# A change to a kernel

A Trainium2 kernel in raw Bass for eight cores. Each change is traced through the code before it is run; then its result is given, and at the end why.

## The inputs

The reference program's inputs, by name, type and shape, before any split over the cores:

~~~text
x: float32 [4, 512, 256]
ctx_1024: float32 [4, 1601, 256]
L0_attn_Wq: float32 [256, 256]
L0_attn_Wk: float32 [256, 256]
L0_attn_Wv: float32 [256, 256]
L0_attn_conv_q: float32 [256, 4]
L0_attn_conv_k: float32 [256, 4]
L0_attn_conv_v: float32 [256, 4]
L0_attn_Wb: float32 [256, 4]
L0_attn_fir_s: float32 [256, 3]
L0_attn_fir_m: float32 [256, 15]
L0_attn_fir_l: float32 [256, 64]
L0_attn_gW1: float32 [5376, 512]
L0_attn_gb1: float32 [512]
L0_attn_gW2: float32 [512, 20]
L0_attn_gb2: float32 [20]
L0_attn_log_tau: float32 [4]
L0_attn_eps_logit: float32 [4, 5]
L0_attn_norm_w: float32 [64]
L0_attn_Wo: float32 [256, 256]
L0_xattn_Wk: float32 [256, 256]
L0_xattn_Wv: float32 [256, 256]
L0_xattn_bv: float32 [256]
L0_xattn_Wq: float32 [256, 256]
L0_xattn_bq: float32 [256]
L0_xattn_Wo: float32 [256, 256]
L0_xattn_bo: float32 [256]
L0_ffn_w_gate: int32 [768, 256]
L0_ffn_w_up: int32 [768, 256]
L0_ffn_w_down: int32 [256, 768]
~~~

## The kernel

This version passes the check below. Parts that the changes do not touch are left out, as marked.

~~~python
from contextlib import ExitStack
import concourse.bass as bass
from concourse import mybir
F32 = mybir.dt.float32
I32 = mybir.dt.int32
ALU = mybir.AluOpType
ACT = mybir.ActivationFunctionType
AX = mybir.AxisListType
P = 128
CORES = 8
NB, L, D, H = 4, 512, 256, 4
DV = D // H
CT = D // P
W, Q = L, L // 2
OWN = W - Q
TW, TQ = W // P, Q // P
C = 64
G = P // C
C2, C4 = C // 2, C // 4
NQ = P // C2
TH = TW * H
STEPS = W // C
OWN_STEP = OWN // C
OWN_STEPS = STEPS - OWN_STEP
CONV_K = 4
FIRS = (3, 15, 64)
NF = len(FIRS)
FB = 8
BLK = Q // FB
WIN = 80
WPB = 4
NWIN = CT * BLK // WPB
NPATH = 5
DELTA, VALUE = 3, 4
NSTAT = 4
HF = 2 * D
HM = HF // P
ROWS = 8
W1_SLOTS = 2
W1_ADDS = 7
S_CTX = 1601
KV = [min(P, S_CTX - P * i) for i in range(-(-S_CTX // P))]
HID = 768
# ... lines 44 to 50 stand in the diff
FILL = {"statistics": 4, "turned statistics": 1, "mixture": 8, "x1": 2}
def sl(buf, p0, n, off, *dims):
    pitch = buf.ap[0][0]
    return bass.AP(buf.tensor, buf.offset + p0 * pitch + off, [[pitch, n]] + [[s, c] for s, c in dims])
# ... lines 55 to 58 left out
CONSTS = P + C + 5
CONV, GB1, GB2, TAU, EPS, NORM, BQ, BV = 0, 24, 28, 48, 52, 72, 73, 75
PARAMS = 77
def build(nc, a, out):
    with ExitStack() as ctx:
        arena = ctx.enter_context(nc.sbuf_tensor("arena", [P, WORDS], F32))
        psum = ctx.enter_context(nc.psum_tensor("psum", [P, 8, 512], F32))
# ... lines 66 to 69 left out
        def new(n, at=None):
# ... lines 71 to 75 left out
        def bank(i, p0, n, off, *dims):
            return sl(psv, p0, n, 512 * i + off, *dims)
        consts, expand, par = new(CONSTS), new(NPATH * P), new(PARAMS)
# ... lines 79 to 83 left out
        r2q, rq, eye2 = new(TQ * H), new(TQ * H), new(C)
        tau_t, tau_inv, eps_p, eps_keep = new(4 * H), new(H), new(H * NPATH), new(H)
        st = new(TQ * P)
        lg, pr, mx, sm, ms, rms = new(TQ * H * NPATH), new(TQ * H * NPATH), new(TQ * H), new(TQ * H), new(TQ * H), new(TQ * H)
# ... lines 88 to 91 left out
        bv_rep, w1_s = new(CT * P), new(HF)
        w1_part, w2_sb = new(NPATH * HF), new(HM * H * NPATH)
        PT, PH = H * NPATH * DV, NPATH * DV
        paths = new(TQ * PT)
        xT = new(CT * W)
        def path(t, first, count):
            tiles = range(TQ) if t is None else (t,)
            return sl(paths, 0, P, tiles[0] * PT + first * DV, (PH, len(tiles) * H), (DV, count), (1, DV))
# ... lines 100 to 106 stand in the diff
        PW = len(KV) * P
        p_sb, pT = new(TQ * PW, A), new(len(KV) * Q, A + TQ * PW)
        assert A + TQ * PW + len(KV) * Q <= top[0]
        B = top[0]
# ... lines 111 to 114 left out
        uw = new(TW * H * 2 * DV)
# ... lines 116 to 120 left out
        t32_sum, m1_next = (y_v[:, i * TH * C2:(i + 1) * TH * C2] for i in range(2))
# ... lines 122 to 124 left out
        hT = new(HM * Q, B + 3072)
# ... lines 126 to 131 left out
        w1_x, b_vo, bo_row = new(CT * HF), new(D), new(D)
# ... lines 133 to 142 left out
        warm, tap_diag = new(2 * P), new(CONV_K * P)
        warm_set, s_x = sem("warm_set"), [sem(f"x{c}_loaded") for c in range(CT)]
        s_wk, s_wv, s_wq = sem("wk_loaded"), sem("wv_loaded"), sem("wq_loaded")
        s_par, s_const, s_wb, s_expand = sem("params_loaded"), sem("consts_loaded"), sem("wbeta_loaded"), sem("expand_loaded")
        par_dve, par_act = sem("par_dve"), sem("par_act")
# ... lines 148 to 150 left out
        q_tap, q_conv, q_silu, q_squared, qss_mm, rq_step, rq_rooted = (
# ... lines 152 to 154 left out
        k_turned, k_kept, v_turned, v_own, kb_ready, vb_ready = (
# ... lines 156 to 158 left out
        fir_mm, fir_act, fir_dve, fir_sent = sem("fir_mm"), sem("fir_act"), sem("fir_dve"), sem("fir_sent")
        v_kept, v_conv_mm = sem("v_kept"), sem("v_conv_mm")
        made = sem("made")
        SCRATCH_SET, ZEROS_SET, ST_SET, DIAGS, EYE2_MADE = 1, 2, 3, 3 + CONV_K, 4 + CONV_K
# ... lines 163 to 166 left out
        m1n_mm, m1n_kept, m2n_mm, u_all_ready = sem("m1n_mm"), sem("m1n_kept"), sem("m2n_mm"), sem("u_all_ready")
        local_mm, loc_ready = sem("local_mm"), sem("loc_ready")
        uw_mm, uw_act, uw_dve = sem("uw_mm"), sem("uw_act"), sem("uw_dve")
        trans_mm, trans_ready, chain_mm, state_ready = sem("trans_mm"), sem("trans_ready"), sem("chain_mm"), sem("state_ready")
        q_less_mm, q_less_ready, o_local_mm, o_mm, o_ready = (
            sem("q_less_mm"), sem("q_less_ready"), sem("o_local_mm"), sem("o_mm"), sem("o_ready"))
        w1_in = [sem(f"w1_in{i}") for i in range(NPATH)]
        w1_add, w1x_in, w2_in, w1s_mm, w1s_ready = (
# ... lines 175 to 181 stand in the diff
            sem("mix_step"), sem("mixed"), sem("mix_sq"), sem("mix_ss"), sem("mix_root"), sem("mix_inv"), sem("mix_done"))
        on_mm, on_kept = sem("on_mm"), sem("on_kept")
        wo_in, wo_scaled, wo_mm, x_own_in = sem("wo_in"), sem("wo_scaled"), sem("wo_mm"), sem("x_own_in")
# ... lines 185 to 199 left out
        PGROUPS = [(4 * g, min(4, len(KV) - 4 * g)) for g in range(-(-len(KV) // 4))]
# ... lines 201 to 204 left out
        def p_views(n):
            t, g = divmod(n, NP)
            g0, count = PGROUPS[g]
# ... lines 208 to 214 left out
        def conv_y(n):
            proj, ct, size, _ = conv_parts(n)
            return (y_k, y_v, y_q)[proj][:, ct * size:(ct + 1) * size]
        def conv_dst(n):
            proj, ct, size, _ = conv_parts(n)
            return (kT, vT, qT)[proj][:, ct * size:(ct + 1) * size]
        def conv_w(n, k):
            proj, ct, _, _ = conv_parts(n)
# ... lines 223 to 230 left out
        def send_fir(queue, t):
            n = BLK // TQ
            for h in range(H):
                queue.dma_start(sl(paths, 0, P, t * PT + h * PH, (1, NF * DV)),
                                sl(fir, BLK * h + n * t, n, 0, (NF * DV, FB), (1, NF * DV))).then_inc(fir_sent, 16)
        def load_w1(queue, p):
# ... lines 237 to 263 stand in the diff
            load_w1(sp, 0)
            sp.dma_start(expand, a["expand"]).then_inc(s_expand, 16)
            load_w1(sp, 1)
            def load_taps(ct):
                n = P * FB * NF
                sp.dma_start(sl(taps, 0, WIN, ct * n, (1, n)), a["taps"][:, ct * n:(ct + 1) * n]).then_inc(taps_in, 16)
            load_taps(0)
            load_taps(1)
            sp.wait_ge(m2_mm, 1)
            sp.wait_ge(w1_add, W1_ADDS)
            load_w1(sp, 2)
            sp.wait_ge(w1_add, 2 * W1_ADDS)
# ... lines 276 to 278 left out
            sp.wait_ge(w1_add, 3 * W1_ADDS)
# ... lines 280 to 349 left out
        def _(act):
# ... lines 351 to 354 left out
            def load_table(function):
                i = next(tables)
                act.activation(scratch[:, i:i + 1], scratch[:, 0:1], function)
# ... lines 358 to 380 left out
            act.activation(eps_p, par[:, EPS:EPS + H * NPATH], ACT.Tanh, scale=0.5).then_inc(par_act, 1)
            act.wait_ge(projected, 4)
            act.activation(conv_y(3), bank(PROJ_BANK[3], 0, P, 0, (1, W)), ACT.Copy).then_inc(v_kept, 1)
            def keep_win(w):
                ct, b = divmod(w, NWIN // CT)
                act.wait_ge(win_mm, w + 1)
                act.activation(sl(win, 0, WIN, ct * P * BLK + b * WPB, (BLK, P), (1, WPB)),
                               bank(WIN_BANK[w % 2], 0, WIN, 0, (1, P), (P, WPB)), ACT.Copy).then_inc(win_kept, 1)
            act.wait_ge(v_conv_mm, 1)
            act.activation(conv_dst(3), bank(PROJ_BANK[3], 0, P, 0, (1, W)), ACT.Silu).then_inc(silu_done, 1)
            for n in (4, 5):
                act.wait_ge(projected, n + 1)
                act.activation(conv_y(n), q_src(n, 0), ACT.Copy, scale=conv_w(n, CONV_K - 1)).then_inc(q_tap, 1)
            for i in range(2):
                act.wait_ge(k_turned, i + 1)
                act.activation(k_tok[:, i * 2 * D:(i + 1) * 2 * D], bank(4 + i, 0, P, 0, (1, 2 * D)), ACT.Copy).then_inc(k_kept, 1)
# ... lines 397 to 424 stand in the diff
            def keep_fir(u):
                act.wait_ge(fir_mm, u + 1)
                src, dst = fir_views(u)
# ... lines 428 to 461 stand in the diff
            act.activation(pr, lg, ACT.Exp).then_inc(exp_done, 1)
            load_table(ACT.Sqrt)
            for i, w in enumerate((w_qk, w_vo)):
                act.wait_ge(fold_mm, i + 1)
                act.activation(w, bank(6 + i, 0, P, 0, (1, 512)), ACT.Copy).then_inc(fold_kept, 1)
            act.wait_ge(fold_mm, 3)
            act.activation(bqk, bank(5, 0, P, 0, (1, CT)), ACT.Copy).then_inc(fold_kept, 1)
            def square_mix(t):
                act.wait_ge(mixed, t + 1)
                act.activation(sq_mix[:, t * D:(t + 1) * D], mix[:, t * D:(t + 1) * D], ACT.Square).then_inc(mix_sq, 1)
# ... lines 472 to 483 left out
            def keep_qk(t):
                act.wait_ge(qk_mm, t + 1)
                for ct in range(CT):
                    act.activation(qk[:, ct * Q + t * P:ct * Q + (t + 1) * P], bank(QK_BANK[t], 0, P, ct * P, (1, P)), ACT.Identity,
                                   bias=bqk[:, ct:ct + 1]).then_inc(qk_kept, 1)
# ... lines 489 to 537 left out
            for n in range(TQ * FT):
# ... lines 539 to 543 left out
                act.activation(sl(sg, 0, P, n % SG * P, (1, P)), bank(FFN_BANK[n], 0, P, 0, (1, P)), ACT.Silu).then_inc(silu_g, 1)
            load_table(ACT.Sqrt)
            for t in range(TQ):
                root_ln(2 * TQ + t)
        @block.tensor
        def _(pe):
# ... lines 550 to 555 stand in the diff
                proj, ct, size, before = conv_parts(n)
                pe.wait_ge((s_wk, s_wv, s_wq)[proj], 16)
# ... lines 558 to 619 left out
            def windows(count):
                for w in range(done_win[0], done_win[0] + count):
                    ct, b = divmod(w, NWIN // CT)
# ... lines 623 to 625 left out
                        pe.wait_ge(silu_done, 4)
                    if w >= 2:
# ... lines 628 to 633 stand in the diff
                    last.then_inc(win_mm, 1)
                done_win[0] += count
            done_fir = [0]
            HALF = FCH // 2
            def filters(halves):
                for i in range(done_fir[0], done_fir[0] + halves):
                    u, half = divmod(i, 2)
                    if i == 0:
                        pe.wait_ge(win_kept, NWIN)
# ... lines 643 to 650 stand in the diff
                            last = pe.matmul(bank(FIR_BANK[u], BLK * h, BLK, j * FB * NF, (1, FB * NF)),
                                             sl(win, 0, WIN, c * BLK, (1, BLK)), sl(taps, 0, WIN, c * FB * NF, (1, FB * NF)),
                                             start=True, stop=True, skip_group_check=True)
# ... lines 654 to 661 stand in the diff
                last = pe.matmul(bank(4, C2 * q, C2, th * C4, (1, C4)), sl(a32, C2 * q, C2, th * C2, (1, C2)),
                                 sl(u32, C2 * q, C2, th * C2 + C4, (1, C4)), start=True, stop=True, skip_group_check=True)
# ... lines 664 to 667 left out
            for i in range(TH * NQ):
                th, q = divmod(i, NQ)
                last = pe.matmul(bank(4, C2 * q, C2, (TH + th) * C4, (1, C4)), sl(t32, C2 * q, C4, th * C2, (1, C2)),
                                 sl(m1, C2 * q, C4, th * C4, (1, C4)), start=True, stop=True, skip_group_check=True)
            last.then_inc(m2_mm, 1)
# ... lines 673 to 678 stand in the diff
                th, g = divmod(i, G)
                last = pe.matmul(bank(6, C * g, C2, th * C2, (1, C2)), sl(a_next, C * g + C2, C2, th * C2, (1, C2)),
# ... lines 681 to 686 stand in the diff
                th, g = divmod(i, G)
                last = pe.matmul(bank(4, C * g, C2, th * C2, (1, C2)), sl(t32_sum, C * g, C2, th * C2, (1, C2)),
                                 sl(m1_next, C * g, C2, th * C2, (1, C2)), start=True, stop=True, skip_group_check=True)
            last.then_inc(m2n_mm, 1)
            turn(vT, (2, 3), 7, v_turned)
            windows(NWIN - done_win[0])
# ... lines 693 to 701 left out
            def local_products(parity):
                pe.wait_ge(q_silu, 1)
                pe.wait_ge(win_kept, NWIN)
                pe.wait_ge(local_mm, parity)
                for h in range(parity, H, 2):
                    ct, p0 = by_head_pair(h)
                    for t in range(TQ):
                        for g in range(G):
                            last = pe.matmul(bank(5, C * g, C, (parity * TQ * CT + t * CT + ct) * C, (1, C)),
                                             sl(kT, p0, DV, ct * W + (TW - TQ + t) * P + g * C, (1, C)),
                                             sl(qT, p0, DV, ct * Q + t * P + g * C, (1, C)), start=True, stop=True,
                                             skip_group_check=True)
                last.then_inc(local_mm, 1)
            def states_within(t):
                pe.wait_ge(vb_ready, t // 2 + 1)
# ... lines 717 to 721 left out
                if t == 2:
                    pe.wait_ge(rq_step, 1)
                if t == 3:
                    pe.wait_ge(v_own, 1)
                for h in range(H):
# ... lines 727 to 741 stand in the diff
            pe.wait_ge(uw_act, 2)
            pe.wait_ge(uw_dve, 2)
            for n in range(1, STEPS - 1):
                t, r0 = chunk(n)
                i, at = trans_at(n)
                for h in range(H):
                    ct, p0 = by_head_pair(h)
                    last = pe.matmul(bank(i, p0, DV, at + ct * DV, (1, DV)), sl(uw, r0, C, uw_of(t, h, 1), (1, DV)),
                                     sl(k_tok, r0, C, t * D + h * DV, (1, DV)), start=True, stop=True, skip_group_check=True)
            last.then_inc(trans_mm, 1)
            for n in range(STEPS - 1):
                t, r0 = chunk(n)
                i, at = state_bank(n)
# ... lines 755 to 763 stand in the diff
                t, r0 = chunk(n)
                for h in range(H):
                    ct, p0 = by_head_pair(h)
                    last = pe.matmul(bank(4 + n % G, p0, DV, own_columns(n) + ct * C, (1, C)), sl(uw, r0, C, uw_of(t, h, 1), (1, DV)),
                                     sl(al_loc, r0, C, ((t - TW + TQ) * H + h) * C, (1, C)), start=True, stop=True,
                                     skip_group_check=True)
                return last
            def outputs_local(n):
                t, r0 = chunk(n)
                for h in range(H):
                    ct, _ = by_head_pair(h)
                    last = pe.matmul(bank(4 + h % 2, r0, C, 256 + own_columns(n) + ct * DV, (1, DV)),
                                     sl(al_loc, r0, C, ((t - TW + TQ) * H + h) * C, (1, C)), sl(uw, r0, C, uw_of(t, h, 0), (1, DV)),
                                     start=(n < OWN_STEP + G and ct == 0), stop=False, skip_group_check=True)
                return last
            def outputs_state(n):
                t, r0 = chunk(n)
                pe.wait_ge(state_ready, n)
                pe.wait_ge(o_local_mm, 1)
                for h in range(H):
                    ct, p0 = by_head_pair(h)
                    last = pe.matmul(bank(4 + h % 2, r0, C, 256 + own_columns(n) + ct * DV, (1, DV)),
                                     sl(qT, p0, DV, ct * Q + (n - OWN_STEP) * C, (1, C)), sl(state(n), p0, DV, ct * DV, (1, DV)),
                                     start=False, stop=True, skip_group_check=True)
                last.then_inc(o_mm, 1)
            def next_state(n):
                pe.wait_ge(state_ready, n)
                i, at = state_bank(n)
                for h in range(H):
                    ct, p0 = by_head_pair(h)
# ... lines 794 to 814 stand in the diff
                    m, k = divmod(i, CT)
                    if i == 0:
                        pe.wait_ge(w1x_in, 16)
                        pe.wait_ge(fir_act, FGROUPS // 2)
# ... lines 819 to 850 stand in the diff
            for t in range(TQ):
                last = pe.transpose(bank(7, 0, P, t * P, (1, P)), st[:, t * P:(t + 1) * P], ident)
            last.then_inc(st_mm, 1)
            keep_warm(6, FILL["turned statistics"])
# ... lines 855 to 861 stand in the diff
                pe.wait_ge(hid_act, m + 1)
                for t in range(TQ):
                    last = pe.matmul(bank(4, 0, P, t * H * NPATH, (1, H * NPATH)), hT[:, m * Q + t * P:m * Q + (t + 1) * P],
                                     sl(w2_sb, 0, P, m * H * NPATH, (1, H * NPATH)), start=(m == 0 and t == 0),
                                     stop=(m == HM - 1), skip_group_check=True)
            last.then_inc(lg_mm, 1)
            pe.wait_ge(fold_in, 64)
            def fold(i, x, y):
                for m in range(CT):
                    for k in range(CT):
                        last = pe.matmul(bank(6 + i, 0, P, m * D, (1, D)), sl(x, 0, P, k * D + m * P, (1, P)),
                                         sl(y, 0, P, k * D, (1, D)), start=(k == 0), stop=(k == CT - 1),
                                         skip_group_check=True)
# ... lines 875 to 998 left out
        def _(dve):
# ... lines 1000 to 1079 left out
            def scale_v(i):
                dve.wait_ge(v_turned, i + 1)
                dve.tensor_tensor(sl(vk, 0, P, uw_of(2 * i, 0, 0), (2 * DV, 2 * H), (1, DV)), bank((2, 7)[i], 0, P, 0, (DV, 2 * H), (1, DV)),
                                  sl(s1, 0, P, 2 * i * H, (1, 2 * H), (0, DV)), ALU.mult).then_inc(vb_ready, 1)
            def conv_q(n):
                first = 3 * (CONV_K - 2) + (n - 2 * CT) * (CONV_K - 2)
                dve.wait_ge(q_tap, n - 2 * CT + 1)
                for k in range(1, CONV_K):
                    if k > 1:
                        dve.wait_ge(tap_step, first + k - 1)
                    dve.scalar_tensor_tensor(out=conv_y(n), in0=q_src(n, k), scalar=conv_w(n, CONV_K - 1 - k), in1=conv_y(n),
                                             op0=ALU.mult, op1=ALU.add).then_inc(tap_step if k < CONV_K - 1 else q_conv, 1)
            def mask_local():
                dve.wait_ge(local_mm, 2)
                n = TQ * CT
                dve.tensor_tensor(sl(al_loc, 0, P, 0, (C, 2), (2 * C, n), (1, C)), bank(5, 0, P, 0, (n * C, 2), (C, n), (1, C)),
                                  sl(consts, 0, P, M_INCL, (0, 2), (0, n), (1, C)), ALU.mult).then_inc(loc_ready, 1)
            dve.wait_ge(m1_mm, 1)
            dve.tensor_copy(m1, bank(4, 0, P, 0, (1, TH * C4))).then_inc(m1_kept, 1)
            dve.wait_ge(next_mm, 1)
# ... lines 1100 to 1121 stand in the diff
            dve.wait_ge(s_step, 4)
# ... lines 1123 to 1129 stand in the diff
            dve.wait_ge(rq_step, 1)
            dve.reciprocal(r2q, r2q).then_inc(rq_step, 1)
            def keep_uw(t):
                dve.wait_ge(uw_mm, UW_ORDER.index(t) + 1)
                dve.tensor_copy(uw[:, t * 512:(t + 1) * 512], bank(4 + t, 0, P, 0, (1, 512))).then_inc(uw_dve, 1)
            def keep_fir(u):
                dve.wait_ge(fir_mm, u + 1)
                src, dst = fir_views(u)
                dve.tensor_copy(dst, src).then_inc(fir_dve, 1)
            keep_uw(2)
            keep_fir(1)
# ... lines 1141 to 1148 stand in the diff
                                  bank(i, 0, P, 0, (CT * DV, count // CT), (DV, CT), (1, DV)),
                                  sl(eye2, 0, P, 0, (0, count // CT), (0, CT), (1, DV)), ALU.add).then_inc(trans_ready, 1)
            def keep_state(n):
# ... lines 1152 to 1217 stand in the diff
            def by_tile(x, n):
                return sl(x, 0, P, 0, (n, TQ), (1, n))
            def both(x, n, first=0):
                return sl(x, 0, P, first, (0, TQ), (1, n))
            def each(x):
                return sl(x, 0, P, 0, (1, TQ * H), (0, NPATH))
            dve.wait_ge(lg_mm, 1)
            dve.tensor_tensor(by_tile(lg, H * NPATH), bank(4, 0, P, 0, (H * NPATH, TQ), (1, H * NPATH)), both(par, H * NPATH, GB2),
                              ALU.add).then_inc(gate_step, 1)
            dve.wait_ge(gate_step, 1)
            dve.tensor_reduce(mx, lg3, AX.X, ALU.max).then_inc(gate_step, 1)
            dve.wait_ge(gate_step, 2)
            dve.tensor_tensor(lg3, lg3, each(mx), ALU.subtract).then_inc(gate_step, 1)
            dve.wait_ge(gate_step, 3)
            dve.wait_ge(par_dve, 7)
            dve.tensor_tensor(sl(lg, 0, P, 0, (H * NPATH, TQ), (NPATH, H), (1, NPATH)),
                              sl(lg, 0, P, 0, (H * NPATH, TQ), (NPATH, H), (1, NPATH)),
                              sl(tau_inv, 0, P, 0, (0, TQ), (1, H), (0, NPATH)), ALU.mult).then_inc(gate_step, 1)
            dve.wait_ge(exp_done, 1)
            dve.tensor_reduce(sm, pr3, AX.X, ALU.add).then_inc(gate_step, 1)
# ... lines 1238 to 1240 left out
            dve.tensor_tensor(by_tile(mx, H), by_tile(mx, H), both(eps_keep, H), ALU.mult).then_inc(gate_step, 1)
            dve.wait_ge(gate_step, 7)
            dve.tensor_tensor(pr3, pr3, each(mx), ALU.mult).then_inc(gate_step, 1)
# ... lines 1244 to 1352 left out
    row, col = np.arange(P)[:, None], np.arange(C)[None, :]
# ... lines 1354 to 1361 left out
    row = np.arange(P)
    h, kind = row // 32, row // 8 % NSTAT
    expand = np.zeros((P, NPATH, P), np.float32)
# ... lines 1365 to 1412 left out
~~~

## The check

Each version is built for the chip and then run in the instruction-level simulator with its race detector on. The run must end, and the outputs must be finite and agree with the reference within bounds. A version can fail by a data race, a semaphore race, a deadlock, NaN or inf, wrong values, a read of memory that it has not written, or a refusal by the build. The simulator fills memory that was never written with NaN and refuses most reads of bytes that still belong to an earlier tile.

## Change 1, to the kernel above

~~~diff
--- before.py
+++ after.py
@@ -44,7 +44,8 @@
 FT = HID // P
 SG = 4
 L2_EPS, LN_EPS = 1e-6, 1e-5
-WARM = 5
+WARM = 6
+FILLED_WINDOWS = (2, 8, 12)
 WORDS = 53200
 FCH = 16
 FGROUPS = DV // FCH
@@ -100,7 +101,7 @@
         A = top[0]
         y_k, y_v, qT, y_q = new(CT * W), new(CT * W), new(CT * Q), new(CT * Q)
         kT, vT, k_tok, vk = new(CT * W), new(CT * W), new(CT * W), new(2 * CT * W)
-        sq_fir, sq_o, sq_v = y_k, vk[:, 0:512], vk[:, 512:1024]
+        sq_fir, sq_o, sq_v = y_k, vk[:, 0:512], y_v[:, 0:512]
         sq_fir = sl(y_k, 0, P, 0, (1, TQ * H * NF * DV))
         mix, sq_mix = kT[:, 0:512], kT[:, 512:1024]
         onT, statsT = vT[:, 0:CT * Q], vT[:, CT * Q:CT * Q + Q]
@@ -175,7 +176,7 @@
             sem("w1_add"), sem("w1x_in"), sem("w2_in"), sem("w1s_mm"), sem("w1s_ready"))
         sq_ready, stat_sum, sqrt_st, st_mm, statsT_ready = (
             sem("sq_ready"), sem("stat_sum"), sem("sqrt_st"), sem("st_mm"), sem("statsT_ready"))
-        SQ_V, SQ_FIR, SQ_O, ALL_SUMS = 1, 2, 3, 6 + 3 * TQ
+        SQ_V, SQ_FIR, SQ_O, ALL_SUMS = 1, 2, 2, 3 + 6 * TQ
         hid_mm, hid_act, lg_mm = sem("hid_mm"), sem("hid_act"), sem("lg_mm")
         gate_step, exp_done = sem("gate_step"), sem("exp_done")
         mix_step, mixed, mix_sq, mix_ss, mix_root, mix_inv, mix_done = (
@@ -237,27 +238,28 @@
             s = p % W1_SLOTS
             queue.dma_start(sl(w1_raw, 0, P, s * ROWS * HF, (1, ROWS * HF)),
                             dr(a["gW1"], (D + p * ROWS * P) * HF, (ROWS * HF, P), (1, ROWS * HF))).then_inc(w1_in[p], 16)
-        FIR_BANK, WIN_BANK = (3, 0, 1, 2), (5, 3)
+        FIR_BANK, WIN_BANK = (3, 0, 2, 3), (5, 3)
         def fir_views(u):
             return (bank(FIR_BANK[u], 0, P, 0, (1, FB), (FB, NF), (FB * NF, FCH)),
                     sl(fir, 0, P, u * FCH, (NF * DV, FB), (DV, NF), (1, FCH)))
         def state(n):
             return states[:, (n - 1) * CT * DV:n * CT * DV]
         def state_bank(n):
-            return 6 + n % G, n // G * CT * DV
+            return (6 + n % G, n // G * CT * DV) if n else (0, 0)
         def trans_at(n):
             return 4 + n % G, (n - 1) // 2 * CT * DV
         def uw_of(t, h, w):
             return t * H * 2 * DV + h * 2 * DV + w * DV
         UW_ORDER = (0, 2, 3, 1)
+        HID_BANK, W1S_BANK = (0, 2, 3, 1), 1
         ON_BANK, WO_BANK, X1T_BANK, QK_BANK = (0, 4), (1, 5), (2, 6), (3, 7)
         FFN_BANK = (0, 1, 2, 4, 5, 6, 0, 1, 2, 3, 4, 5)
         block = ctx.enter_context(nc.Block())
         @block.sync
         def _(sp):
+            sp.dma_start(par, a["params"]).then_inc(s_par, 16)
             for ct in range(CT):
                 sp.dma_start(sl(xT, 0, P, ct * W, (1, W)), a["xT"][ct * P:(ct + 1) * P, :]).then_inc(s_x[ct], 16)
-            sp.dma_start(par, a["params"]).then_inc(s_par, 16)
             sp.dma_start(sl(w_beta, 0, P, 0, (H, CT), (1, H)),
                          a["Wb"].rearrange("(c p) n -> p c n", p=P)).then_inc(s_wb, 16)
             sp.dma_start(consts, a["consts"]).then_inc(s_const, 16)
@@ -397,28 +399,36 @@
             load_table(ACT.Sqrt)
             act.wait_ge(s_step, 2)
             act.activation(rn, r2, ACT.Sqrt).then_inc(rooted, 1)
-            for w in range(6):
+            for w in range(4):
                 keep_win(w)
+            load_table(ACT.Silu)
+            keep_win(4)
+            keep_win(5)
             act.wait_ge(m1n_mm, 1)
             act.activation(sl(m1_next, 2 * C2, C2, 0, (1, TH * C2)), bank(6, 2 * C2, C2, 0, (1, TH * C2)), ACT.Copy
                            ).then_inc(m1n_kept, 1)
             keep_win(6)
+            act.wait_ge(q_conv, 2)
+            act.activation(qT, y_q, ACT.Silu).then_inc(q_silu, 1)
             keep_win(7)
             act.wait_ge(made, ZEROS_SET)
             act.wait_ge(m2n_mm, 1)
             act.activation(sl(u_all, 2 * C2, C2, 3 * C2, (P, TH), (1, C2)), bank(4, 2 * C2, C2, 0, (C2, TH), (1, C2)), ACT.Copy
                            ).then_inc(u_all_ready, 1)
-            for w in range(8, 14):
-                keep_win(w)
-            load_table(ACT.Silu)
-            act.wait_ge(q_conv, 2)
-            act.activation(qT, y_q, ACT.Silu).then_inc(q_silu, 1)
-            for w in range(14, NWIN):
+            for w in range(8, NWIN):
                 keep_win(w)
             act.wait_ge(q_silu, 1)
             act.activation(y_q, qT, ACT.Square).then_inc(q_squared, 1)
             act.wait_ge(vb_ready, 2)
             act.activation(path(None, VALUE, 1), bank(7, 0, P, 0, (DV, TQ * H), (1, DV)), ACT.Copy).then_inc(v_own, 1)
+            act.wait_ge(v_own, 1)
+            act.activation(sq_v, path(None, VALUE, 1), ACT.Square).then_inc(sq_ready, 1)
+            load_table(ACT.Exp)
+            act.wait_ge(par_dve, 1)
+            act.activation(tau_t[:, H:2 * H], tau_t[:, 0:H], ACT.Exp, scale=-1.0).then_inc(par_act, 1)
+            act.wait_ge(par_act, 2)
+            act.activation(tau_t[:, 2 * H:3 * H], tau_t[:, H:2 * H], ACT.Ln, bias=1.0).then_inc(par_act, 1)
+            load_table(ACT.Sqrt)
             def keep_uw(t):
                 act.wait_ge(uw_mm, UW_ORDER.index(t) + 1)
                 act.activation(uw[:, t * 512:(t + 1) * 512], bank(4 + t, 0, P, 0, (1, 512)), ACT.Copy).then_inc(uw_act, 1)
@@ -428,34 +438,27 @@
                 act.activation(dst, src, ACT.Copy).then_inc(fir_act, 1)
             keep_fir(0)
             keep_uw(0)
+            act.wait_ge(rq_step, 2)
+            act.activation(rq, r2q, ACT.Sqrt).then_inc(rq_rooted, 1)
             keep_uw(3)
             keep_fir(2)
-            act.wait_ge(uw_mm, TW)
-            act.activation(sq_v, path(None, VALUE, 1), ACT.Square).then_inc(sq_ready, 1)
             act.wait_ge(fir_act, FGROUPS // 2)
             act.wait_ge(fir_dve, FGROUPS // 2)
             send_fir(act, 1)
-            load_table(ACT.Exp)
-            act.wait_ge(par_dve, 1)
-            act.activation(tau_t[:, H:2 * H], tau_t[:, 0:H], ACT.Exp, scale=-1.0).then_inc(par_act, 1)
-            act.wait_ge(par_act, 2)
-            act.activation(tau_t[:, 2 * H:3 * H], tau_t[:, H:2 * H], ACT.Ln, bias=1.0).then_inc(par_act, 1)
-            load_table(ACT.Sqrt)
-            act.wait_ge(rq_step, 2)
-            act.activation(rq, r2q, ACT.Sqrt).then_inc(rq_rooted, 1)
             act.wait_ge(fir_sent, 16 * TQ * H)
             act.activation(sq_fir, path(None, 0, NF), ACT.Square).then_inc(sq_ready, 1)
-            act.wait_ge(o_ready, 2)
-            act.activation(sq_o, path(None, DELTA, 1), ACT.Square).then_inc(sq_ready, 1)
+            for t in range(TQ):
+                act.wait_ge(o_ready, 2 * (t + 1))
+                act.activation(sq_o[:, t * D:(t + 1) * D], path(t, DELTA, 1), ACT.Square).then_inc(sq_ready, 1)
             act.wait_ge(w1s_mm, 1)
-            act.activation(w1_s, bank(3, 0, P, 0, (1, HF)), ACT.Copy).then_inc(w1s_ready, 1)
+            act.activation(w1_s, bank(W1S_BANK, 0, P, 0, (1, HF)), ACT.Copy).then_inc(w1s_ready, 1)
             act.wait_ge(stat_sum, ALL_SUMS)
             act.activation(sl(st, 0, P, 3, (32, TQ * H), (NSTAT, NPATH)), sl(st, 0, P, 1, (32, TQ * H), (NSTAT, NPATH)), ACT.Sqrt
                            ).then_inc(sqrt_st, 1)
             load_table(ACT.Gelu)
             for m in range(HM):
                 act.wait_ge(hid_mm, m + 1)
-                act.activation(hT[:, m * Q:(m + 1) * Q], bank(m, 0, P, 0, (1, Q)), ACT.Gelu, bias=par[:, GB1 + m:GB1 + m + 1]
+                act.activation(hT[:, m * Q:(m + 1) * Q], bank(HID_BANK[m], 0, P, 0, (1, Q)), ACT.Gelu, bias=par[:, GB1 + m:GB1 + m + 1]
                                ).then_inc(hid_act, 1)
             load_table(ACT.Exp)
             act.wait_ge(gate_step, 4)
@@ -550,6 +553,10 @@
             def keep_warm(into, times=1):
                 for _ in range(times):
                     pe.matmul(bank(into, 0, P, 0, (1, 2 * P)), warm[:, 0:P], warm, start=True, stop=True, skip_group_check=True)
+            def fill(into, times=1):
+                for _ in range(times):
+                    pe.matmul(bank(into, 0, P, 0, (1, 4 * P)), warm[:, 0:P], sl(warm, 0, P, 0, (0, 2), (1, 2 * P)), start=True,
+                              stop=True, skip_group_check=True)
             pe.wait_ge(warm_set, 1)
             keep_warm(5, WARM)
             def project(n):
@@ -628,6 +635,8 @@
                         pe.wait_ge(win_kept, w - 1)
                     if b == 0:
                         pe.wait_ge(silu_done, 3 + ct)
+                    if w in FILLED_WINDOWS:
+                        fill(WIN_BANK[w % 2])
                     for i in range(WPB):
                         first = OWN + FB * (b * WPB + i + 1) - WIN
                         last = pe.transpose(bank(WIN_BANK[w % 2], 0, WIN, i * P, (1, P)), sl(vT, 0, P, ct * W + first, (1, WIN)), ident)
@@ -643,8 +652,10 @@
                         pe.wait_ge(taps_in, 16 * CT)
                     if u == 1:
                         pe.wait_ge(q_conv, 2)
+                    if u == 2:
+                        pe.wait_ge(vb_ready, 1)
                     if u == 3:
-                        pe.wait_ge(vb_ready, 1)
+                        pe.wait_ge(fir_act, 1)
                     for j in range(half * HALF, (half + 1) * HALF):
                         for h in range(H):
                             c = h * DV + u * FCH + j
@@ -654,8 +665,24 @@
                     if half:
                         last.then_inc(fir_mm, 1)
                 done_fir[0] += halves
+            done_w1s = [0]
+            def sum_statistics(count):
+                for i in range(done_w1s[0], done_w1s[0] + count):
+                    p, half = divmod(i, 2)
+                    if i == 0:
+                        pe.wait_ge(s_expand, 16)
+                        pe.wait_ge(q_conv, 1)
+                    if half == 0:
+                        pe.wait_ge(w1_add, W1_ADDS * (p + 1))
+                    last = pe.matmul(bank(W1S_BANK, 0, P, half * D, (1, D)), sl(expand, 0, P, p * P, (1, P)),
+                                     sl(w1_part, 0, P, p * HF + half * D, (1, D)), start=(i == 0), stop=(p == NPATH - 1),
+                                     skip_group_check=True)
+                    if i == 2 * NPATH - 1:
+                        last.then_inc(w1s_mm, 1)
+                done_w1s[0] += count
             windows(2)
             pe.wait_ge(k_kept, 1)
+            fill(4, 2)
             pe.wait_ge(u32_ready, 1)
             for i in range(TH * NQ):
                 th, q = divmod(i, NQ)
@@ -673,6 +700,7 @@
             pe.wait_ge(t_lanes, 4)
             turn(vT, (0, 1), 2, v_turned)
             windows(2)
+            sum_statistics(2)
             pe.wait_ge(a_next_ready, 2)
             pe.wait_ge(u32_done, 1)
             for i in range(TH * G):
@@ -681,6 +709,7 @@
                                  sl(u32, C * g + C2, C2, th * C2, (1, C2)), start=True, stop=True, skip_group_check=True)
             last.then_inc(m1n_mm, 1)
             windows(2)
+            sum_statistics(2)
             pe.wait_ge(t32_done, 1)
             pe.wait_ge(m1n_kept, 2)
             for i in range(TH * G):
@@ -727,15 +756,20 @@
                     last = pe.matmul(bank(4 + t, 0, P, h * 2 * DV, (1, 2 * DV)), sl(u_all, 0, P, (t * H + h) * P, (1, P)),
                                      sl(vk, 0, P, uw_of(t, h, 0), (1, 2 * DV)), start=True, stop=True, skip_group_check=True)
                 last.then_inc(uw_mm, 1)
+            pe.wait_ge(q_conv, 2)
+            fill(0)
             filters(1)
             local_products(0)
             query_norms()
+            fill(0)
             filters(1)
             local_products(1)
             for t in UW_ORDER:
                 filters(1)
                 states_within(t)
             filters(2)
+            pe.wait_ge(fir_dve, 1)
+            fill(0)
             def chunk(n):
                 t, g = divmod(n, G)
                 return t, C * g
@@ -755,9 +789,10 @@
                 for h in range(H):
                     ct, p0 = by_head_pair(h)
                     last = pe.matmul(bank(i, p0, DV, at + ct * DV, (1, DV)), sl(k_tok, r0, C, t * D + h * DV, (1, DV)),
-                                     sl(uw, r0, C, uw_of(t, h, 0), (1, DV)), start=(n < G and ct == 0), stop=(n == 0),
+                                     sl(uw, r0, C, uw_of(t, h, 0), (1, DV)), start=(n <= G and ct == 0), stop=(n == 0),
                                      skip_group_check=True)
-            last.then_inc(chain_mm, 1)
+                if n == 0:
+                    last.then_inc(chain_mm, 1)
             def own_columns(n):
                 return (n - OWN_STEP) // G * CT * C
             def queries_less(n):
@@ -794,21 +829,6 @@
                     last = pe.matmul(bank(i, p0, DV, at + ct * DV, (1, DV)), sl(m_t, p0, DV, ((n - 1) * CT + ct) * DV, (1, DV)),
                                      sl(state(n), p0, DV, ct * DV, (1, DV)), start=False, stop=True, skip_group_check=True)
                 last.then_inc(chain_mm, 1)
-            done_w1s = [0]
-            def sum_statistics(count):
-                for i in range(done_w1s[0], done_w1s[0] + count):
-                    p, half = divmod(i, 2)
-                    if i == 0:
-                        pe.wait_ge(s_expand, 16)
-                        pe.wait_ge(fir_act, 1)
-                    if half == 0:
-                        pe.wait_ge(w1_add, W1_ADDS * (p + 1))
-                    last = pe.matmul(bank(3, 0, P, half * D, (1, D)), sl(expand, 0, P, p * P, (1, P)),
-                                     sl(w1_part, 0, P, p * HF + half * D, (1, D)), start=(i == 0), stop=(p == NPATH - 1),
-                                     skip_group_check=True)
-                    if i == 2 * NPATH - 1:
-                        last.then_inc(w1s_mm, 1)
-                done_w1s[0] += count
             done_hid = [0]
             def hidden_tokens(count):
                 for i in range(done_hid[0], done_hid[0] + count):
@@ -819,32 +839,35 @@
                         pe.wait_ge(fir_dve, FGROUPS // 2)
                     if m == HM - 1:
                         pe.wait_ge(w1s_ready, 1)
-                    pe.matmul(bank(m, 0, P, 0, (1, Q)), sl(w1_x, 0, P, k * HF + m * P, (1, P)), sl(xT, 0, P, k * W + OWN, (1, Q)),
+                    pe.matmul(bank(HID_BANK[m], 0, P, 0, (1, Q)), sl(w1_x, 0, P, k * HF + m * P, (1, P)), sl(xT, 0, P, k * W + OWN, (1, Q)),
                               start=(k == 0), stop=False, skip_group_check=True)
                 done_hid[0] += count
+            pe.wait_ge(trans_ready, 1)
+            next_state(1)
+            queries_less(4)
+            queries_less(6)
             pe.wait_ge(trans_ready, 2)
-            next_state(1)
-            for n in (4, 6, 5, 7):
-                last = queries_less(n)
-            last.then_inc(q_less_mm, 1)
             next_state(2)
+            queries_less(5)
+            queries_less(7).then_inc(q_less_mm, 1)
+            next_state(3)
             sum_statistics(2)
-            next_state(3)
+            next_state(4)
             pe.wait_ge(q_less_ready, 2)
-            for n in (4, 6, 5, 7):
-                last = outputs_local(n)
-            last.then_inc(o_local_mm, 1)
-            next_state(4)
-            sum_statistics(2)
+            outputs_local(4)
+            outputs_local(6)
             next_state(5)
+            outputs_local(5)
+            outputs_local(7).then_inc(o_local_mm, 1)
             outputs_state(4)
             outputs_state(5)
             next_state(6)
+            sum_statistics(2)
             outputs_state(6)
+            outputs_state(7)
+            hidden_tokens((HM - 1) * CT)
             sum_statistics(2)
-            outputs_state(7)
-            sum_statistics(4)
-            hidden_tokens(HM * CT)
+            hidden_tokens(CT)
             keep_warm(6, FILL["statistics"])
             pe.wait_ge(stat_sum, ALL_SUMS)
             pe.wait_ge(sqrt_st, 1)
@@ -855,7 +878,7 @@
             pe.wait_ge(statsT_ready, 1)
             pe.wait_ge(w1s_ready, 1)
             for m in range(HM):
-                pe.matmul(bank(m, 0, P, 0, (1, Q)), sl(w1_s, 0, P, m * P, (1, P)), statsT, start=False, stop=True,
+                pe.matmul(bank(HID_BANK[m], 0, P, 0, (1, Q)), sl(w1_s, 0, P, m * P, (1, P)), statsT, start=False, stop=True,
                           skip_group_check=True).then_inc(hid_mm, 1)
             pe.wait_ge(w2_in, 16)
             for m in range(HM):
@@ -1100,22 +1123,20 @@
             join(1)
             join(3)
             conv_q(4)
-            conv_q(5)
             dve.wait_ge(m2_mm, 1)
             later = sl(u32, 0, P, C4, (C2, TH), (1, C4))
             dve.tensor_tensor(later, later, bank(4, 0, P, TH * C4, (C4, TH), (1, C4)), ALU.add).then_inc(u32_done, 1)
             dve.wait_ge(u32_done, 1)
             dve.transpose(t32_sum, u32).then_inc(t32_done, 1)
+            conv_q(5)
             def place(q):
                 dve.tensor_copy(sl(u_all, C2 * q, C2, C2 * q, (P, TH), (1, C2)), sl(u32, C2 * q, C2, 0, (C2, TH), (1, C2))
                                 ).then_inc(u_all_ready, 1)
+            dve.wait_ge(m1n_mm, 1)
+            dve.tensor_copy(sl(m1_next, 0, C2, 0, (1, TH * C2)), bank(6, 0, C2, 0, (1, TH * C2))).then_inc(m1n_kept, 1)
             dve.wait_ge(made, ZEROS_SET)
             place(0)
             place(1)
-            dve.wait_ge(m1n_mm, 1)
-            dve.tensor_copy(sl(m1_next, 0, C2, 0, (1, TH * C2)), bank(6, 0, C2, 0, (1, TH * C2))).then_inc(m1n_kept, 1)
-            place(2)
-            place(3)
             dve.wait_ge(rooted, 1)
             dve.wait_ge(beta_ready, 2)
             dve.tensor_tensor(s1, rn, beta, ALU.mult).then_inc(s_step, 1)
@@ -1123,7 +1144,35 @@
             dve.wait_ge(m2n_mm, 1)
             dve.tensor_copy(sl(u_all, 0, C2, C2, (P, TH), (1, C2)), bank(4, 0, C2, 0, (C2, TH), (1, C2))).then_inc(u_all_ready, 1)
             scale_v(0)
+            place(2)
+            place(3)
             scale_v(1)
+            def st_of(first, count, kind, t=None):
+                return sl(st, 0, P, (t or 0) * P + first * NSTAT + kind, (32, H if t is not None else TQ * H), (NSTAT, count))
+            def sums(first, count, t=None):
+                x = path(t, first, count)
+                dve.tensor_reduce(st_of(first, count, 0, t), x, AX.X, ALU.add).then_inc(stat_sum, 1)
+                dve.tensor_reduce(st_of(first, count, 2, t), x, AX.X, ALU.add, apply_absolute_value=True).then_inc(stat_sum, 1)
+            def fir_sum(t, absolute):
+                dve.wait_ge(fir_sent, 16 * TQ * H)
+                dve.tensor_reduce(st_of(0, NF, 2 if absolute else 0, t), path(t, 0, NF), AX.X, ALU.add,
+                                  apply_absolute_value=absolute).then_inc(stat_sum, 1)
+            def fir_squares(t):
+                dve.wait_ge(sq_ready, SQ_FIR)
+                n = H * NF * DV
+                dve.tensor_reduce(st_of(0, NF, 1, t), sl(y_k, 0, P, t * n, (NF * DV, H), (DV, NF), (1, DV)), AX.X, ALU.add
+                                  ).then_inc(stat_sum, 1)
+            dve.wait_ge(made, ST_SET)
+            dve.wait_ge(v_own, 1)
+            sums(VALUE, 1)
+            dve.wait_ge(sq_ready, SQ_V)
+            dve.tensor_reduce(st_of(VALUE, 1, 1), sl(sq_v, 0, P, 0, (DV, TQ * H), (DV, 1), (1, DV)), AX.X, ALU.add).then_inc(stat_sum, 1)
+            dve.wait_ge(par_act, 1)
+            dve.tensor_scalar(eps_p, eps_p, 0.1, 0.1, ALU.mult, ALU.add).then_inc(par_dve, 1)
+            dve.wait_ge(par_dve, 3)
+            dve.tensor_reduce(eps_keep, sl(eps_p, 0, P, 0, (NPATH, H), (1, NPATH)), AX.X, ALU.add).then_inc(par_dve, 1)
+            dve.wait_ge(par_dve, 4)
+            dve.tensor_scalar(eps_keep, eps_keep, -1.0, 1.0, ALU.mult, ALU.add).then_inc(par_dve, 1)
             dve.wait_ge(qss_mm, 1)
             dve.tensor_scalar(r2q, bank(6, 0, P, 0, (1, TQ * H)), L2_EPS, None, ALU.add).then_inc(rq_step, 1)
             mask_local()
@@ -1141,8 +1190,7 @@
             keep_uw(1)
             keep_fir(3)
             dve.wait_ge(made, EYE2_MADE)
-            dve.wait_ge(trans_mm, 1)
-            for n in (1, 2):
+            def keep_transitions(n):
                 i, _ = trans_at(n)
                 count = (STEPS - 2) // G * CT
                 dve.tensor_tensor(sl(m_t, 0, P, (n - 1) * CT * DV, (G * CT * DV, count // CT), (DV, CT), (1, DV)),
@@ -1152,66 +1200,50 @@
                 dve.wait_ge(chain_mm, n)
                 i, at = state_bank(n - 1)
                 dve.tensor_copy(state(n), bank(i, 0, P, at, (1, CT * DV))).then_inc(state_ready, 1)
+            def keep_outputs(t):
+                dve.wait_ge(o_mm, 2 * (t + 1))
+                for parity in range(2):
+                    dve.tensor_tensor(sl(paths, 0, P, t * PT + parity * PH + DELTA * DV, (2 * PH, CT), (1, DV)),
+                                      bank(4 + parity, 0, P, 256 + t * CT * DV, (DV, CT), (1, DV)),
+                                      sl(rq, 0, P, t * H + parity, (2, CT), (0, DV)), ALU.mult).then_inc(o_ready, 1)
+            def delta_sums(t):
+                dve.wait_ge(o_ready, 2 * (t + 1))
+                sums(DELTA, 1, t)
+            def delta_squares(t):
+                dve.wait_ge(sq_ready, SQ_O + t + 1)
+                dve.tensor_reduce(st_of(DELTA, 1, 1, t), sl(sq_o, 0, P, t * D, (DV, H), (DV, 1), (1, DV)), AX.X, ALU.add
+                                  ).then_inc(stat_sum, 1)
+            dve.wait_ge(trans_mm, 1)
+            keep_transitions(1)
             keep_state(1)
-            def st_of(first, count, kind, t=None):
-                return sl(st, 0, P, (t or 0) * P + first * NSTAT + kind, (32, H if t is not None else TQ * H), (NSTAT, count))
-            def sums(first, count):
-                x = path(None, first, count)
-                dve.tensor_reduce(st_of(first, count, 0), x, AX.X, ALU.add).then_inc(stat_sum, 1)
-                dve.tensor_reduce(st_of(first, count, 2), x, AX.X, ALU.add, apply_absolute_value=True).then_inc(stat_sum, 1)
-            def fir_sum(t, absolute):
-                dve.wait_ge(fir_sent, 16 * TQ * H)
-                dve.tensor_reduce(st_of(0, NF, 2 if absolute else 0, t), path(t, 0, NF), AX.X, ALU.add,
-                                  apply_absolute_value=absolute).then_inc(stat_sum, 1)
-            def fir_squares(t):
-                dve.wait_ge(sq_ready, SQ_FIR)
-                n = H * NF * DV
-                dve.tensor_reduce(st_of(0, NF, 1, t), sl(y_k, 0, P, t * n, (NF * DV, H), (DV, NF), (1, DV)), AX.X, ALU.add
-                                  ).then_inc(stat_sum, 1)
-            def square_sums(first, count, squares, ready):
-                dve.wait_ge(sq_ready, ready)
-                dve.tensor_reduce(st_of(first, count, 1), squares, AX.X, ALU.add).then_inc(stat_sum, 1)
-            def by_groups(x, count):
-                return sl(x, 0, P, 0, (count * DV, TQ * H), (DV, count), (1, DV))
-            dve.wait_ge(made, ST_SET)
-            dve.wait_ge(v_own, 1)
-            sums(VALUE, 1)
-            square_sums(VALUE, 1, by_groups(sq_v, 1), SQ_V)
-            dve.wait_ge(par_act, 1)
-            dve.tensor_scalar(eps_p, eps_p, 0.1, 0.1, ALU.mult, ALU.add).then_inc(par_dve, 1)
-            dve.wait_ge(par_dve, 3)
-            dve.tensor_reduce(eps_keep, sl(eps_p, 0, P, 0, (NPATH, H), (1, NPATH)), AX.X, ALU.add).then_inc(par_dve, 1)
-            dve.wait_ge(par_dve, 4)
-            dve.tensor_scalar(eps_keep, eps_keep, -1.0, 1.0, ALU.mult, ALU.add).then_inc(par_dve, 1)
+            keep_transitions(2)
+            keep_state(2)
             dve.wait_ge(par_act, 3)
             dve.tensor_tensor(tau_pos, tau_pos, tau_ln, ALU.add).then_inc(par_dve, 1)
             dve.wait_ge(par_dve, 6)
             dve.reciprocal(tau_inv, tau_pos).then_inc(par_dve, 1)
-            keep_state(2)
+            keep_state(3)
             dve.wait_ge(q_less_mm, 1)
             for g in range(G):
                 q = sl(qT, 0, P, g * C, (P, TQ), (Q, CT), (1, C))
                 dve.tensor_tensor(q, q, bank(4 + g, 0, P, 0, (CT * C, TQ), (C, CT), (1, C)), ALU.add).then_inc(q_less_ready, 1)
-            keep_state(3)
             keep_state(4)
+            keep_state(5)
             fir_sum(0, False)
-            keep_state(5)
+            keep_state(6)
+            dve.wait_ge(rq_rooted, 1)
+            keep_outputs(0)
             fir_sum(0, True)
-            keep_state(6)
+            keep_state(7)
             fir_sum(1, False)
-            keep_state(7)
             fir_sum(1, True)
-            dve.wait_ge(o_mm, OWN_STEPS)
-            dve.wait_ge(rq_rooted, 1)
-            for parity in range(2):
-                dve.tensor_tensor(sl(paths, 0, P, parity * PH + DELTA * DV, (PT, TQ), (2 * PH, CT), (1, DV)),
-                                  bank(4 + parity, 0, P, 256, (CT * DV, TQ), (DV, CT), (1, DV)),
-                                  sl(rq, 0, P, parity, (H, TQ), (2, CT), (0, DV)), ALU.mult).then_inc(o_ready, 1)
+            delta_sums(0)
+            keep_outputs(1)
             fir_squares(0)
             fir_squares(1)
-            dve.wait_ge(o_ready, 2)
-            sums(DELTA, 1)
-            square_sums(DELTA, 1, by_groups(sq_o, 1), SQ_O)
+            delta_squares(0)
+            delta_sums(1)
+            delta_squares(1)
             dve.wait_ge(st_mm, 1)
             dve.tensor_copy(statsT, bank(7, 0, P, 0, (1, Q))).then_inc(statsT_ready, 1)
             lg3, pr3 = sl(lg, 0, P, 0, (NPATH, TQ * H), (1, NPATH)), sl(pr, 0, P, 0, (NPATH, TQ * H), (1, NPATH))
~~~

### Trace

**Step 1. Hunks in order.**
- Constants: `WARM` 6, `FILLED_WINDOWS`.
- `sq_v` moves from `vk[:, 512:1024]` to `y_v[:, 0:512]`.
- `SQ_O` 2, `ALL_SUMS = 3 + 6 * TQ`.
- `FIR_BANK` (3,0,2,3); `state_bank(0)` is bank 0; new `HID_BANK`, `W1S_BANK`; the `par` load goes first.
- ACT: windows, Silu of q, value squares, tau and `rq` reordered; `sq_o` per tile.
- PE: `fill`; filter waits; `sum_statistics` starts earlier, in bank 1; `start=(n <= G ...)`; `chain_mm` after n=0; state and output calls interleaved.
- DVE: `conv_q(5)` and `place` moved; value sums earlier; `keep_transitions`, `keep_outputs` and the delta sums split.

**Step 2. Can `sq_v` overwrite live data?** TH=16 and C2=32, so `t32_sum` is `y_v[:, 0:512]`, exactly the new `sq_v`; `m1_next` is the other half. The readers of `t32_sum` are the matmuls ending in `m2n_mm`. ACT passes `act.wait_ge(m2n_mm, 1)` before the square, so the overlap is closed. The removed `act.wait_ge(uw_mm, TW)` guarded `vk`; `sq_o` still writes `vk[:, 0:512]`, but only after `o_ready`, which follows `o_mm`, issued after every `uw_mm` matmul.

**Step 3. Do the counts agree?** `stat_sum`: value 3, FIR sums 4, FIR squares 2, delta sums 4, delta squares 2, total 15 = 3+12. `sq_ready`: value 1, FIR 2, outputs 3 and 4; `SQ_O + t + 1` gives 3 and 4. `par_dve` keeps its order 3, 4, 5, 6, 7. `sum_statistics` is called with 2 five times, 10 = 2·NPATH halves.

**Step 4. Do the new waits on ACT and DVE deadlock?** ACT waits for `q_conv` 2 between `keep_win(6)` and `keep_win(7)`. DVE's `conv_q(5)` needs `q_tap` 2, given by ACT earlier, and `m2_mm`, which PE issues before the later windows. `m1n_kept` 2 needs `m1n_mm`, issued before windows 6 and 7. DVE then waits for `v_own`; ACT gets there after `vb_ready` 2 and the windows, which PE issues without needing later DVE work. ACT's wait for `rq_step` 2 needs `qss_mm` and `local_mm` 2, both PE work not behind ACT's `keep_uw(3)`. No cycle appears in the printed lines.

**Step 5. Are the FIR, hidden and statistics banks free?** FIR u=3 reuses bank 3 after u=0 and waits for `fir_act` 1, given by `keep_fir(0)`. u=2 in bank 2 waits for `vb_ready` 1, after `scale_v(0)` read bank 2. `fill(0)` before the chain waits for `fir_dve` 1, so u=1 has left bank 0. Hidden m=0..2 use banks 0, 2, 3 behind `fir_act` 2 and `fir_dve` 2, and bank 0's state was read before `state_ready` 1. m=3 in bank 1 waits for `w1s_ready`. Bank 1 at `q_conv` 1 depends on `PROJ_BANK`, which is left out; so do earlier DVE reads of bank 4 before `fill(4, 2)`. Neither is guessed at.

**Step 6. Do the window fills hit kept data?** At w=2 the wait is `win_kept` 1, so window 0 has left bank 5; at w=8 it is 7 and at w=12 it is 11. The fill comes after that wait and before the transposes into the same bank. Closed for windows.

**Step 7. Chain with bank 0.** n=0 starts bank 0, n=1 starts bank 7 at column 0, n=2 starts bank 6 at column 128. Later n in banks 6 and 7 find cleared bits and overwrite other columns, which the Trainium skill's PSUM page allows: the first matmul in the bank × quadrant clears, later ones on disjoint columns overwrite. The early `chain_mm` releases `keep_state(1)` on bank 0 only, while PE works in 6 and 7. Nothing is lost.

**Step 8. Is bank 4 free at `queries_less(4)`?** The new PE order is `pe.wait_ge(trans_ready, 1)`, `next_state(1)`, `queries_less(4)`, `queries_less(6)`, and only then `pe.wait_ge(trans_ready, 2)`.

DVE's order is `keep_transitions(1)`, `keep_state(1)`, `keep_transitions(2)`, `keep_state(2)`. `trans_at(n)` returns `4 + n % G` with G=2: n=1 is bank 5 and n=2 is bank 4. So `trans_ready` 1 says bank 5 has been read, and bank 4 is read by `keep_transitions(2)`, which brings it to 2. That read covers columns 0..383: M_2, M_4, M_6 at `at` 0, 128, 256.

`queries_less(n)` writes `bank(4 + n % G, p0, DV, own_columns(n) + ct * C, ...)` with `start=True`. n=4 gives bank 4, columns 0..127; n=6 gives bank 4, columns 128..255. These are the bytes of M_2 and M_4. Is there a hidden wait? Its printed body has none: `t, r0 = chunk(n)`, then the matmul loop.

`next_state(1)` waits for `state_ready` 1, raised by `keep_state(1)`, which stands before `keep_transitions(2)` on DVE. So that does not order the read either. From `state_ready` 1, PE runs four small matmuls and then writes bank 4, while DVE starts its `tensor_tensor` over the same bank. The old code waited for `trans_ready` 2 first. No edge orders this PE write after this DVE read. It is an overlap in address and a bank conflict on the same quadrants; the skill's PSUM page says the hardware does not arbitrate such access.

**Step 9. Are the output reads separated from PE too?** `keep_outputs(0)` waits for `o_mm` 2 and `rq_rooted`, then reads banks 4 and 5, all partitions. PE goes on to `next_state(6)` and `outputs_state(6)`, which waits for `state_ready` 6. DVE raises that in `keep_state(6)`, just before `keep_outputs(0)`. `outputs_state(6)` then writes rows 0..63 of banks 4 and 5 at columns 384..511, while the read covers 256..383. The addresses differ, but bank and quadrants are the same, and nothing orders them. `outputs_state(7)` waits for `state_ready` 7, after `keep_outputs(0)`, so it is safe. This is a second, later conflict.

**Step 10. Remaining places.** `outputs_local` keeps the order 4, 6, 5, 7, so starts on rows 0..63 and 64..127 precede the non-start groups there. `place(2)` and `place(3)` move behind `scale_v(0)`; the `u_all_ready` wait in `states_within` is not printed.

**Step 11. Weighing.** The earliest fault shown is step 8: `queries_less(4)` into bank 4 with only `trans_ready` 1, against the read by `keep_transitions(2)`. The missing order holds on every schedule, so a race detector is expected to report it before any comparison of values. Wrong M_2 and M_4 would be its consequence. Step 9 is met later and is of the same kind. The forecast is a data race in PSUM.

Verdict before the run: it fails with a data race (chance of passing: 3 in 100).

### Result

The version failed with a data race.

~~~text
PsumBankConflict: PSUM bank conflict (core 0): PE WRITE(psum) and the earlier PE WRITE(psum) both use PSUM bank 7, partitions 0-31, and nothing orders them: the earlier instruction is PE instruction #757 and engine PE is only synchronized with PE instructions through #738. PSUM collision: two Tensor Engine matmuls from different row tiles (stationary operands at SBUF partitions 64 and 0, tiling mode 64x64) write the same PSUM bank quadrant (partitions 0-63 and 0-63) without ordering. The PE array runs different row tiles of one tiling mode concurrently; on trn2 this is NRT error 1004 (PSUM_COLLISION) at 4 or more fp32 columns per matmul and silently wrong sums at 1-2 columns.
Prior Instruction I-1246 :  PE Matmult out=[dt.float32@psum_set+3904:[[4096, 64], [1, 64]]] in=[dt.float32@arena_set+3428314:[[53200, 64], [1, 64]], dt.float32@arena_set+3419994:[[53200, 64], [1, 64]]] start_tensor_calc=False stop_tensor_calc=False tile_size=(64, 64) tile_position=(64, 0) 
Current Instruction I-1254 :  PE Matmult wait:S[state_ready]>=1 out=[dt.float32@psum_set+3584:[[4096, 64], [1, 64]]] in=[dt.float32@arena_set+1546:[[53200, 64], [1, 64]], dt.float32@arena_set+25818:[[53200, 64], [1, 64]]] start_tensor_calc=False stop_tensor_calc=True tile_size=(64, 64) tile_position=(0, 0) 
~~~

## Trying a fix

Both writes are PE's. The earlier, I-1246, writes psum 3904 = 7·512 + 320: n=5, ct=1 of the loop that starts the states, with operands at partition 64 because `chunk(5)` gives row 64. The current, I-1254, writes 3584, bank 7 column 0: `next_state(1)` from partition 0. Change 1 raised `chain_mm` under `if n == 0:`, so `state_ready` 1 covers PE only through #738, four matmuls per step before #757's step n=5. Formerly it covered the whole loop. PE must therefore wait for that loop's last matmul before `next_state(1)`; keeping the early `chain_mm` keeps the early first state. `trans_mm` can carry this as its second count. The faults of steps 8 and 9 need curing too: bank 5's queries go first, and `outputs_state(6)` waits for `o_ready` 2.

~~~diff
--- before.py
+++ after.py
@@ -794,4 +794,5 @@
                 if n == 0:
                     last.then_inc(chain_mm, 1)
+            last.then_inc(trans_mm, 1)
             def own_columns(n):
                 return (n - OWN_STEP) // G * CT * C
@@ -844,11 +845,12 @@
                 done_hid[0] += count
             pe.wait_ge(trans_ready, 1)
+            pe.wait_ge(trans_mm, 2)
             next_state(1)
-            queries_less(4)
-            queries_less(6)
+            queries_less(5)
+            queries_less(7)
             pe.wait_ge(trans_ready, 2)
             next_state(2)
-            queries_less(5)
-            queries_less(7).then_inc(q_less_mm, 1)
+            queries_less(4)
+            queries_less(6).then_inc(q_less_mm, 1)
             next_state(3)
             sum_statistics(2)
@@ -864,4 +866,5 @@
             next_state(6)
             sum_statistics(2)
+            pe.wait_ge(o_ready, 2)
             outputs_state(6)
             outputs_state(7)
~~~

`trans_mm` 2 covers every starting matmul in banks 6 and 7. DVE still waits for count 1, and PE's second increment follows the first. `trans_ready` 1 frees bank 5 for queries 5 and 7; `trans_ready` 2 frees bank 4 for 4 and 6. `o_ready` 2 needs `o_mm` 2, `rq_rooted`, earlier states and what DVE waits for before them, such as `fir_sent`; none of these needs PE work behind the new wait, so no cycle appears. A later conflict or a left-out user of `trans_mm` remains the risk. A pass is likely. Chance of passing: 82 in 100.

The patched version passed the check.

The pass confirms that with `trans_mm` 2 before `next_state(1)` the reported pair is ordered; the patched version was not run on a chip. The patch cures the fault and keeps the early `chain_mm`. It gives up the overlap of `next_state(1)` with the starting loop and of `outputs_state(6)` with `keep_outputs(0)`. The hunks for steps 8 and 9 were not tested alone, so the run does not prove either one necessary.

## Why change 1 failed

The rule comes from the message and the Trainium skill's PSUM page: matmuls from different row tiles of one tiling mode may not write one bank and quadrant unordered, even at disjoint columns. Before the change, the single `chain_mm` increment after the whole loop protected these lines, through `keep_state(1)` and `state_ready` 1.

If the two matmuls overlap in time, the PSUM page says that a chip is harmed: 64 columns exceed the 4 at which error 1004 was measured. Overlap in time on a chip: not run.

The trace in hindsight. The trace reached the outcome by a wrong cause: step 8 decided it, on a DVE read of bank 4, while the message names two PE writes to bank 7.
Step 7 is false in "Nothing is lost". `keep_state(1)` does read bank 0 only, but `state_ready` 1, which that call raises, also releases `next_state(1)`, which writes bank 7.
Step 11 is false: "The earliest fault shown is step 8"; `next_state(1)` precedes `queries_less(4)`.
Steps 8 and 9 find further conflicts that the printed lines bear out, though no run reported them. The patched version orders both: it issues `queries_less(5)` and `(7)` first, and waits for `o_ready` 2 before `outputs_state(6)`.
Step 5 left banks 1 and 4 open on left-out lines. The pass reports no fault there, but does not show which lines order them.

To carry over. When an increment moves from the end of a matmul loop to its first trip, list every later instruction that relied on it, directly or through another engine's semaphore. For a matmul, check whether it writes the same PSUM bank and quadrant from another row tile than the matmuls no longer covered.
